# A change to a kernel

A Trainium2 kernel in raw Bass for eight cores. Each change is traced through the code before it is run; then its result is given, and at the end why.

## The inputs

From the reference program:

~~~python
kernel_name = 'mk_flamingo_gated_d2_seqx_r4_b06db5'
~~~

The reference program's inputs, by name, type and shape, before any split over the cores:

~~~text
x: float32 [16, 128, 256]
ctx_1024: float32 [16, 128, 256]
g_xattn: float32 [2]
g_ffn: float32 [2]
L0_xattn_W_Q: float32 [256, 1024]
L0_xattn_W_K: float32 [256, 1024]
L0_xattn_W_V: float32 [256, 1024]
L0_xattn_W_O: float32 [1024, 256]
L0_ffn_gate_w: float32 [32, 256]
L0_ffn_gate_up_w: float32 [32, 256, 256]
L0_ffn_down_w: float32 [32, 256, 128]
L1_xattn_Wq: float32 [256, 256]
L1_xattn_bq: float32 [256]
L1_xattn_Wk: float32 [256, 256]
L1_xattn_bk: float32 [256]
L1_xattn_Wv: float32 [256, 256]
L1_xattn_bv: float32 [256]
L1_ffn_router_w: float32 [4, 256]
L1_ffn_rn_g: float32 [256]
L1_ffn_rn_b: float32 [256]
L1_ffn_w1: float32 [4, 256, 512]
L1_ffn_ln_g: float32 [4, 512]
L1_ffn_ln_b: float32 [4, 512]
L1_ffn_w2: float32 [4, 512, 256]
L1_ffn_on_g: float32 [256]
L1_ffn_on_b: float32 [256]
~~~

## The kernel

This version passes the check below. Parts that the changes do not touch are left out, as marked.

~~~python
from contextlib import ExitStack
import concourse.bass as bass
from concourse import mybir
F32 = mybir.dt.float32
F32R = mybir.dt.float32r
ALU = mybir.AluOpType
ACT = mybir.ActivationFunctionType
AX_X = mybir.AxisListType.X
CORES = 8
P = 128
D = 256
KC = D // P
SEQS, SEQ = 16, 128
TILES = SEQS // CORES
TOK = TILES * SEQ
HEADS, DH = 16, 64
HD = HEADS * DH
CH = HD // P
UH = 8
UNITS = TILES * HEADS // UH
UC = UH // 2
EXPERTS, TOPK, XD = 32, 8, 128
UP = KC * 2 * XD
EW = UP + D
PAIRS = EXPERTS // 2
RAW_SLOTS = 3
SPLIT_SLOTS = 8
WK_PARTS, WQ_PARTS = ((0, 2), (2, 4), (4, 8)), ((0, 4), (4, 8))
H_SLOTS = 3
XA_AT = CH - 4
DENSE_FROM = 22
# ... lines 32 to 34 left out
EPS_LN = 1e-5
EPS_GATE = 1e-8
PASSES = ((0, 0), (0, 1), (1, 0))
NORMS = ([("A", 2)] + [(f"{n}{t}", 1) for n in "BCD" for t in range(TILES)] + [("R", 2)]
         + [(f"H{e}{t}", 1) for e in range(E1) for t in range(TILES)] + [(f"O{t}", 1) for t in range(TILES)])
NORM_NO = {name: n for n, (name, _) in enumerate(NORMS)}
NORM_AT = {name: sum(k for _, k in NORMS[:n]) for n, (name, _) in enumerate(NORMS)}
NORM_TILES = sum(k for _, k in NORMS)
SMALL = {"g": 4, "gate": KC * EXPERTS, "router": KC * E1, "bq": KC, "bk": KC, "rn_g": KC, "rn_b": KC,
         "ln_g": E1 * HC1, "ln_b": E1 * HC1, "bv": D, "on_g": D, "on_b": D}
RING_JOBS = ([f"K{c}" for c in range(CH)] + [f"Q{c}" for c in range(CH)] + [f"V{n}" for n in range(4)]
# ... lines 46 to 48 left out
def program(nc, dram):
    with ExitStack() as stack:
        def sb(name, shape, dt=F32, where=stack):
            return where.enter_context(nc.sbuf_tensor(name, shape, dt))
        def pair(name, shape, where=stack):
            return [sb(f"{name}_hi", shape, F32R, where), sb(f"{name}_lo", shape, F32R, where)]
        def bank(name):
            return stack.enter_context(nc.psum_tensor(name, [P, 512], F32))
        def sems(names):
            return [stack.enter_context(nc.semaphore(n)) for n in names.split()]
# ... lines 59 to 75 left out
        rmean = sb("rmean", [P, TILES])
        ones, warm = sb("ones", [P, P]), sb("warm", [P, 2])
        small = sb("small", [P, sum(SMALL.values())])
        vec, at = {}, 0
# ... lines 80 to 98 left out
            kT, qT = (sb(n, [P, CH, TOK], F32, a) for n in ("kT", "qT"))
            oT_hi = sb("oT_hi", [P, CH, TOK], F32R, a)
            v, vs = (sb(n, [P, TILES, HD], F32, a) for n in ("v", "vs"))
            probs = sb("probs", [P, TILES, HEADS, SEQ], F32, a)
        with ExitStack() as over_a:
            wo_hi = sb("wo_hi", [P, CH, D], F32R, over_a)
            wq_lo, wv_lo = (sb(f"{n}_lo", [P, KC, HD], F32R, over_a) for n in ("wq", "wv"))
            wo_lo = sb("wo_lo", [P, CH, D], F32R, over_a)
            for n in ("kT", "qT"):
                sb(f"under_{n}", [P, CH, TOK], F32, over_a)
            cw = {n: sb(n, [P, KC, D], F32, over_a) for n in ("ak_raw", "av_raw")}
            sb("under_oT", [P, CH * TOK - 2 * KC * D], F32, over_a)
            for n in ("v", "vs"):
                sb(f"under_{n}", [P, TILES, HD], F32, over_a)
            wq_hi, wv_hi = (sb(f"{n}_hi", [P, KC, HD], F32R, over_a) for n in ("wq", "wv"))
        with ExitStack() as over_wq:
            sb("under_wk", [P, KC, HD], F32, over_wq)
            oT_lo = sb("oT_lo", [P, CH, TOK], F32R, over_wq)
        wq, wv, wo_parts, oT_parts = [wq_hi, wq_lo], [wv_hi, wv_lo], [wo_hi, wo_lo], [oT_hi, oT_lo]
        with ExitStack() as d:
            wd_raw = {n: sb(f"{n}_raw", [P, E1, KC * H1], F32, d) for n in ("w1", "w2")}
            w1 = pair("w1", [P, E1, KC * H1], d)
            z = sb("z", [P, 2, TILES, H1], F32, d)
            a32 = sb("a32", [P, 4, 2, TOK], F32, d)
            oacc, xb, oz, out = (sb(n, [P, TILES, D], F32, d) for n in ("oacc", "xb", "oz", "outs"))
            stack.push(d.pop_all())
        with ExitStack() as b:
            moe_raw = sb("moe_raw", [P, RAW_SLOTS, 2, EW], F32, b)
            moe = pair("moe", [P, SPLIT_SLOTS, EW], b)
            silu, h32 = (sb(n, [P, 2, TOK], F32, b) for n in ("silu", "h32"))
            hx = pair("hx", [P, H_SLOTS, TOK], b)
        with ExitStack() as c:
            xcT = sb("xcT", [P, KC, TOK], F32, c)
            cp, cpT = (sb(n, [P, TILES, P], F32, c) for n in ("cp", "cpT"))
            xdT = pair("xdT", [P, KC, TOK], c)
            w2 = pair("w2", [P, E2S, HC1 * D], c)
            ax = pair("ax", [P, 4, 2, TOK], c)
            stack.push(c.pop_all())
        ring = [bank(f"ring{n}") for n in range(2)]
        sc = [bank(f"sc{n}") for n in range(4)]
        py = [bank(f"py{n}") for n in range(2)]
        ctx_in, x_in, wv_in, wo_in, cw_in, aq_in, small_in, wd_in, out_done = sems(
            "ctx_in x_in wv_in wo_in cw_in aq_in small_in wd_in out_done")
        wk_in, wq_in = (sems(" ".join(f"{n}_in{c}" for c, _ in parts)) for n, parts in (("wk", WK_PARTS), ("wq", WQ_PARTS)))
        moe_in = sems(" ".join(f"moe_in{n}" for n in range(RAW_SLOTS)))
        const_done, tg_done, job_done, warm_done = sems("const_done tg_done job_done warm_done")
        st_done, mv_done, ve_done, rstd_done, shift_done, xn_done = sems("st_done mv_done ve_done rstd_done shift_done xn_done")
        ctx_hi, ctx_lo, xa_turned, xa_hi, wv_high, wv_split, wo_high, wo_split, c_hi, c_lo = sems(
            "ctx_high ctx_split xa_turned xa_hi wv_high wv_split wo_high wo_split c_hi c_lo")
        o_hi = sems("o_hi0 o_hi1 o_hi2 o_hi3")
        wq_split = sems("wq_split0 wq_split1")
        wq_high = sems("wq_high0 wq_high1")
        kq_out, xa_out, v_out, s_done, neg_done, exp_done, rinv_done, vs_done, pv_done, o_out, o_done, xa_upd = sems(
            "kq_out xa_out v_out s_done neg_done exp_done rinv_done vs_done pv_done o_out o_done xa_upd")
        xb_hi, xb_lo, gate_hi, gate_lo, blog_done, bex_done, b_step, share_done = sems(
            "xb_hi xb_lo gate_hi gate_lo blog_done bex_done b_step share_done")
        whi_done, wlo_done, g_done, u_done, silu_done, h32_done, hhi_done, hlo_done, down_done, y_done = sems(
            "whi_done wlo_done g_done u_done silu_done h32_done hhi_done hlo_done down_done y_done")
        ckv_out, bq_done, xc_out, cs_done, cneg_done, cexp_done, cinv_done, coef_done, cp_out, cu_done, xc_upd = sems(
            "ckv_out bq_done xc_out cs_done cneg_done cexp_done cinv_done coef_done cp_out cu_done xc_upd")
        wd_hi, wd_lo, xd_hi, xd_lo, rscaled_done, rg_hi, rg_lo, rsum_done, rmean_done, rshift_done, dlogits_done, dlog_done, dex_done, d_step = sems(
            "wd_hi wd_lo xd_hi xd_lo rscaled_done rg_hi rg_lo rsum_done rmean_done rshift_done dlogits_done dlog_done dex_done d_step")
        w2_hi, w2_lo, ax_hi, ax_lo, hid_done, z_done, a32_done, second_done, oacc_done, fold_done, oz_done, out_ready = sems(
            "w2_high w2_split ax_high ax_split hid_done z_done a32_done second_done oacc_done fold_done oz_done out_ready")
        job_no = {name: n for n, name in enumerate(RING_JOBS)}
        taken = {f"K{c}": (kq_out, c + 1) for c in range(CH)} | {f"Q{c}": (kq_out, CH + c + 1) for c in range(CH)}
        taken |= {f"V{n}": (v_out, n + 1) for n in range(4)} | {"XB0": (xb_lo, 1), "XB1": (xb_lo, 2)}
        taken |= {"CK0": (ckv_out, 1), "CK1": (ckv_out, 2), "CM0": (ckv_out, 3), "CM1": (ckv_out, 4), "CV0": (ckv_out, 5), "CV1": (ckv_out, 6), "RS": (rsum_done, 1), "LG": (blog_done, 1), "L": (dlogits_done, TILES)}
        for t in range(TILES):
            taken |= {f"XC{t}": (xc_out, t + 1), f"CP{t}": (cp_out, t + 1),
                      f"XD{t}": (xd_lo, t + 1)}
        taken |= {f"Z{e}{h}": (a32_done, 4 * e + 2 * h + 2) for e in range(E1) for h in range(2)}
        def bank_of(name):
            return ring[job_no[name] % 2]
        def done_value(name):
            return job_no[name] + 1
        def at_tile(t):
            return slice(t * P, t * P + P)
        def query_part(n):
            return slice(None), slice(None), slice(WQ_PARTS[n][0] * P, WQ_PARTS[n][1] * P)
        def attended_bank(u):
            return sc[0] if u == UNITS - 1 else py[0]
        def second_bank(e, t):
            return sc[0][:, 0:D] if (e, t) == (E1 - 1, 1) else py[e % 2][:, t * D:t * D + D]
        def down_bank(e, t):
            return (*py, *ring)[(e + t * (e == EXPERTS - 1)) % 4][:, t * D:t * D + D]
        def unit(u):
            return u * UH // HEADS, u * UC % CH
        CONSTS = 4
        block = stack.enter_context(nc.Block())
        @block.sync
        def _(sp):
            for name, parts, sem in (("wk", WK_PARTS, wk_in), ("wq", WQ_PARTS, wq_in)):
                for (c0, c1), landed in zip(parts, sem):
                    sp.dma_start(w[name][:, :, c0 * P:c1 * P], dram[name][:, :, c0 * P:c1 * P]).then_inc(landed, 16)
                    if landed is wk_in[1]:
                        sp.dma_start(x[:, :, :], dram["x"]).then_inc(x_in, 16)
            sp.dma_start(small[:, :], dram["small"]).then_inc(small_in, 16)
            sp.dma_start(w["wv"][:, :, :], dram["wv"]).then_inc(wv_in, 16)
            sp.dma_start(wo[:, :, :], dram["wo"]).then_inc(wo_in, 16)
            for n in cw:
                sp.dma_start(cw[n][:, :, :], dram[n.removesuffix("_raw")]).then_inc(cw_in, 16)
            sp.dma_start(aq[:, :, :], dram["aq"]).then_inc(aq_in, 16)
            for p in range(PAIRS):
                if p >= RAW_SLOTS:
                    sp.wait_ge(wlo_done, 2 * (p - RAW_SLOTS) + 2)
                sp.dma_start(moe_raw[:, p % RAW_SLOTS, :, :], dram["moe"][p, :, :, :]).then_inc(moe_in[p % RAW_SLOTS], 16)
                if p == RAW_SLOTS + 3:
                    sp.wait_ge(o_done, TILES)
                    for n in ("w1", "w2"):
                        sp.dma_start(wd_raw[n][:, :, :], dram[n]).then_inc(wd_in, 16)
            for t in range(TILES):
                sp.wait_ge(out_ready, t + 1)
                sp.dma_start(dram["out"][:, t, :], out[:, t, :]).then_inc(out_done, 16)
            sp.wait_ge(out_done, 16 * TILES)
        @block.gpsimd
        def _(pool):
            pool.memset(ones[:, :], 1.0).then_inc(const_done, 1)
            pool.memset(ident[:, :], 0.0).then_inc(const_done, 1)
            pool.memset(neghalf[:, :], -0.5).then_inc(const_done, 1)
# ... lines 219 to 221 left out
            def rsqrt(name):
                pool.wait_ge(ve_done, NORM_NO[name] + 1)
                n, k = NORM_AT[name], dict(NORMS)[name]
                pool.tensor_tensor(rstd[:, n:n + k], ve[:, n:n + k], neghalf[:, 0:k], ALU.pow).then_inc(rstd_done, 1)
            def weights_lo(e):
                pool.wait_ge(whi_done, e + 1)
                s = e % SPLIT_SLOTS
                pool.tensor_tensor(moe[1][:, s, :], moe_raw[:, e // 2 % RAW_SLOTS, e % 2, :], moe[0][:, s, :].bitcast(F32),
                                   ALU.subtract).then_inc(wlo_done, 1)
            def dense_lo(e):
                pool.wait_ge(wd_hi, e + 1)
                pool.tensor_tensor(w1[1][:, e, :], wd_raw["w1"][:, e, :], w1[0][:, e, :].bitcast(F32), ALU.subtract).then_inc(wd_lo, 1)
# ... lines 234 to 248 left out
            def second_lo(e):
                pool.wait_ge(w2_hi, e + 1)
                pool.tensor_tensor(w2[1][:, e, :], wd_raw["w2"][:, e, :], w2[0][:, e, :].bitcast(F32), ALU.subtract).then_inc(w2_lo, 1)
# ... lines 252 to 259 left out
        def _(act):
            act.dma_start(ctxT[:, :, :], dram["ctxT"]).then_inc(ctx_in, 16)
            def weights_hi(e):
                act.wait_ge(moe_in[e // 2 % RAW_SLOTS], 16 * (e // 2 // RAW_SLOTS + 1))
                if e >= SPLIT_SLOTS:
                    act.wait_ge(down_done, TILES * (e - SPLIT_SLOTS + 1))
                act.activation(moe[0][:, e % SPLIT_SLOTS, :], moe_raw[:, e // 2 % RAW_SLOTS, e % 2, :], ACT.Copy).then_inc(whi_done, 1)
            def exps(u):
                b, c0 = unit(u)
                act.wait_ge(neg_done, u + 1)
                for j in range(2):
                    for c in range(UC):
                        ins = act.activation(probs[:, b, 2 * (c0 + c) + j, :], sc[2 * (u % 2) + j][:, at_tile(c)], ACT.Exp,
                                             bias=neg[:, u, c, j:j + 1], accum_out=sums[:, u, c, j:j + 1])
                ins.then_inc(exp_done, 1)
            def x_hi(name, dst, t, sem):
                act.wait_ge(job_done, done_value(name))
                act.activation(dst[0][:, :, at_tile(t)], bank_of(name)[:, 0:D].rearrange("p (k n) -> p k n", k=KC),
                               ACT.Copy).then_inc(sem, 1)
            for c in range(CH):
                if c == CH - 2:
                    act.wait_ge(wq_in[1], 16)
                    act.activation(wq[0][query_part(1)], w["wq"][query_part(1)], ACT.Copy).then_inc(wq_high[1], 1)
                if c == XA_AT:
                    act.wait_ge(xa_turned, 1)
                    act.activation(xaT[0][:, :, :], sc[0][:, :].rearrange("p (k n) -> p k n", k=KC), ACT.Copy).then_inc(xa_hi, 1)
                act.wait_ge(job_done, done_value(f"K{c}"))
                act.activation(kT[:, c, :], bank_of(f"K{c}")[:, 0:TOK], ACT.Copy).then_inc(kq_out, 1)
            for c in range(CH):
                act.wait_ge(job_done, done_value(f"Q{c}"))
                act.activation(qT[:, c, :], bank_of(f"Q{c}")[:, 0:TOK], ACT.Copy, scale=DH ** -0.5).then_inc(kq_out, 1)
            act.wait_ge(small_in, 16)
            act.activation(tg[:, :], graw, ACT.Tanh).then_inc(tg_done, 1)
            act.activation(gate[0][:, :, :], gate_raw, ACT.Copy).then_inc(gate_hi, 1)
            ahead = iter(range(SPLIT_SLOTS))
            for u in range(UNITS):
                if u == 0:
                    weights_hi(next(ahead))
                    weights_hi(next(ahead))
                if u == 2:
                    act.wait_ge(job_done, done_value("V3"))
                exps(u)
            act.wait_ge(const_done, CONSTS)
            act.activation(warm[:, 0:1], neghalf[:, 0:1], ACT.Silu).then_inc(warm_done, 1)
            weights_hi(next(ahead))
            for u in range(UNITS // 2, UNITS):
                b, c0 = unit(u)
                act.wait_ge(pv_done, u + 1)
                act.activation(oT_parts[0][:, c0:c0 + UC, at_tile(b)], attended_bank(u)[:, :].rearrange("p (c n) -> p c n", c=UC),
                               ACT.Copy).then_inc(o_hi[u], 1)
            for e in ahead:
                weights_hi(e)
            for t in range(TILES):
                x_hi(f"XB{t}", xbT, t, xb_hi)
            for e in range(EXPERTS):
                act.wait_ge(g_done, e + 1)
                if e >= 2:
                    act.wait_ge(h32_done, e - 1)
                act.activation(silu[:, e % 2, :], sc[e % 2][:, 0:TOK], ACT.Silu).then_inc(silu_done, 1)
                if e + SPLIT_SLOTS - 2 >= SPLIT_SLOTS and e + SPLIT_SLOTS - 2 < EXPERTS:
                    weights_hi(e + SPLIT_SLOTS - 2)
                act.wait_ge(h32_done, e + 1)
                if e >= H_SLOTS:
                    act.wait_ge(down_done, TILES * (e - H_SLOTS + 1))
                act.activation(hx[0][:, e % H_SLOTS, :], h32[:, e % 2, :], ACT.Copy).then_inc(hhi_done, 1)
                if e == 1:
                    act.wait_ge(blog_done, 1)
                    act.activation(bex[:, :, :], blog[:, :, :], ACT.Exp).then_inc(bex_done, 1)
                if 0 <= e - DENSE_FROM < E1:
                    n = e - DENSE_FROM
                    act.wait_ge(wd_in, 32)
                    act.activation(w1[0][:, n, :], wd_raw["w1"][:, n, :], ACT.Copy).then_inc(wd_hi, 1)
            act.activation(warm[:, 1:2], neghalf[:, 0:1], ACT.Exp).then_inc(warm_done, 1)
            def second_hi(e):
                act.wait_ge(down_done, TILES * EXPERTS)
                act.activation(w2[0][:, e, :], wd_raw["w2"][:, e, :], ACT.Copy).then_inc(w2_hi, 1)
            second_hi(0)
            second_hi(1)
            for t in range(TILES):
                act.wait_ge(job_done, done_value(f"XC{t}"))
                act.activation(xcT[:, :, at_tile(t)], bank_of(f"XC{t}")[:, 0:D].rearrange("p (k n) -> p k n", k=KC),
                               ACT.Copy).then_inc(xc_out, 1)
            for t in range(TILES):
                act.wait_ge(cneg_done, t + 1)
                act.activation(cp[:, t, :], sc[t][:, 0:P], ACT.Exp, bias=cneg[:, t:t + 1],
                               accum_out=csums[:, t:t + 1]).then_inc(cexp_done, 1)
            for t in range(TILES):
                act.wait_ge(job_done, done_value(f"CP{t}"))
                act.activation(cpT[:, t, :], bank_of(f"CP{t}")[:, 0:P], ACT.Copy).then_inc(cp_out, 1)
            second_hi(2)
            for t in range(TILES):
                x_hi(f"XD{t}", xdT, t, xd_hi)
            def normalise(e):
                for t in range(TILES):
                    n, at = e * TILES + t, NORM_AT[f"H{e}{t}"]
                    act.wait_ge(shift_done, n + 1)
                    if e >= 2:
                        act.wait_ge(job_done, done_value(f"Z{e - 2}1"))
                    act.activation(z[:, e % 2, t, :], sc[n % 4][:, :], ACT.Identity, scale=rstd[:, at:at + 1],
                                   bias=shift[:, at:at + 1]).then_inc(z_done, 1)
            def relu(e):
                for h in range(2):
                    name, n = f"Z{e}{h}", 2 * e + h
                    act.wait_ge(job_done, done_value(name))
                    if n >= 4:
                        act.wait_ge(ax_lo, n - 3)
                    for c in range(2):
                        k = e * HC1 + 2 * h + c
                        act.activation(a32[:, n % 4, c, :], bank_of(name)[:, c * TOK:c * TOK + TOK], ACT.Relu,
                                       scale=vec["ln_g"][:, k:k + 1], bias=vec["ln_b"][:, k:k + 1]).then_inc(a32_done, 1)
# ... lines 370 to 378 left out
        def _(dve):
            def moments(name, src, ready=None):
                n, k = NORM_AT[name], dict(NORMS)[name]
                for t in range(k):
                    if ready is not None:
                        dve.wait_ge(*ready(t))
                    dve.bn_stats(stats[:, n + t, :], src(t)).then_inc(st_done, 1)
                for t in range(k):
                    dve.wait_ge(st_done, n + t + 1)
                    dve.bn_aggr(mv[:, n + t, :], stats[:, n + t, :]).then_inc(mv_done, 1)
                dve.wait_ge(mv_done, n + k)
                dve.tensor_scalar(ve[:, n:n + k], mv[:, n:n + k, 1], EPS_LN, None, ALU.add).then_inc(ve_done, 1)
            def normed(name, dst, src, sem):
                dve.wait_ge(rstd_done, NORM_NO[name] + 1)
                for t in range(dict(NORMS)[name]):
                    n = NORM_AT[name] + t
                    dve.tensor_scalar(dst(t), src(t), mv[:, n, 0:1], rstd[:, n:n + 1], ALU.subtract, ALU.mult).then_inc(sem, 1)
            def x_lo(name, src, t, hi, lo, dst):
                dve.wait_ge(hi, t + 1)
                dve.tensor_tensor(dst[1][:, :, at_tile(t)], src, dst[0][:, :, at_tile(t)].bitcast(F32), ALU.subtract).then_inc(lo, 1)
            def halves(name):
                return bank_of(name)[:, 0:D].rearrange("p (k n) -> p k n", k=KC)
            dve.memset(dex[:, :, :], -1.0).then_inc(d_step, 1)
            dve.wait_ge(x_in, 16)
            moments("A", lambda t: x[:, t, :])
            normed("A", lambda t: xn[:, t, :], lambda t: x[:, t, :], xn_done)
            def query_weights_lo(n):
                at = query_part(n)
                dve.wait_ge(wq_high[n], 1)
                dve.tensor_tensor(wq[1][at], w["wq"][at], wq[0][at].bitcast(F32), ALU.subtract).then_inc(wq_split[n], 1)
# ... lines 409 to 411 left out
            dve.wait_ge(xa_hi, 1)
            dve.tensor_tensor(xaT[1][:, :, :], sc[0][:, :].rearrange("p (k n) -> p k n", k=KC), xaT[0][:, :, :].bitcast(F32),
                              ALU.subtract).then_inc(xa_out, 1)
            query_weights_lo(1)
# ... lines 416 to 423 left out
            def c_weights_split():
                dve.wait_ge(cw_in, 16 * len(cw))
                for n, (parts, raw) in enumerate(((ak, cw["ak_raw"]), (av, cw["av_raw"]))):
                    dve.tensor_copy(parts[0][:, :, :], raw[:, :, :]).then_inc(c_hi, 1)
                    dve.wait_ge(c_hi, n + 1)
                    dve.tensor_tensor(parts[1][:, :, :], raw[:, :, :], parts[0][:, :, :].bitcast(F32), ALU.subtract).then_inc(c_lo, 1)
            def minus_max(u):
                dve.wait_ge(s_done, u + 1)
                for j in range(2):
                    ins = dve.tensor_reduce(neg[:, u, :, j], sc[2 * (u % 2) + j][:, :].rearrange("p (c n) -> p c n", c=UC), AX_X,
                                            ALU.max, negate=True)
                ins.then_inc(neg_done, 1)
            def values_out(n):
                t, half = n // 2, n % 2
                dve.wait_ge(job_done, done_value(f"V{n}"))
                dve.tensor_copy(v[:, t, half * 512:half * 512 + 512], bank_of(f"V{n}")[:, :]).then_inc(v_out, 1)
            def scale_values(u):
                b, c0 = unit(u)
                dve.wait_ge(exp_done, u + 1)
                dve.reciprocal(rinv[:, u, :, :], sums[:, u, :, :]).then_inc(rinv_done, 1)
                dve.wait_ge(rinv_done, u + 1)
                dve.wait_ge(v_out, u + 1)
                at = slice(c0 * P, (c0 + UC) * P)
                dve.tensor_tensor(vs[:, b, at].rearrange("p (h n) -> p h n", h=UH), v[:, b, at].rearrange("p (h n) -> p h n", h=UH),
                                  rinv[:, u, :, :].rearrange("p c j -> p (c j)").unsqueeze(2).broadcast_to([P, UH, DH]),
                                  ALU.mult).then_inc(vs_done, 1)
            def attended_out(u):
                b, c0 = unit(u)
                at = (slice(None), slice(c0, c0 + UC), at_tile(b))
                values = attended_bank(u)[:, :].rearrange("p (c n) -> p c n", c=UC)
                if b == 0:
                    dve.wait_ge(pv_done, u + 1)
                    dve.tensor_copy(oT_parts[0][at], values).then_inc(o_hi[u], 1)
                dve.wait_ge(o_hi[u], 1)
                dve.tensor_tensor(oT_parts[1][at], values, oT_parts[0][at].bitcast(F32), ALU.subtract).then_inc(o_out, 1)
            def add_attention(b):
                dve.wait_ge(o_done, b + 1)
                dve.scalar_tensor_tensor(x[:, b, :], py[1][:, b * D:b * D + D], tg[:, 0:1], x[:, b, :],
                                         ALU.mult, ALU.add).then_inc(xa_upd, 1)
                moments(f"B{b}", lambda _: x[:, b, :], lambda _: (xa_upd, b + 1))
            def c_keys(c):
                dve.wait_ge(job_done, done_value(f"CK{c}"))
                dve.tensor_scalar(ckT[:, c, :], bank_of(f"CK{c}")[:, 0:TOK], vec["bk"][:, c:c + 1], None, ALU.add).then_inc(ckv_out, 1)
            def c_queries_keys(c):
                dve.wait_ge(job_done, done_value(f"CM{c}"))
                dve.tensor_scalar(cmT[:, c, :], bank_of(f"CM{c}")[:, 0:TOK], D ** -0.5, None, ALU.mult).then_inc(ckv_out, 1)
            def c_values(t):
                dve.wait_ge(job_done, done_value(f"CV{t}"))
                dve.tensor_tensor(cv[:, t, :], bank_of(f"CV{t}")[:, 0:D], vec["bv"], ALU.add).then_inc(ckv_out, 1)
            def x_b(b):
                normed(f"B{b}", lambda _: xn[:, b, :], lambda _: x[:, b, :], xn_done)
            dve.wait_ge(small_in, 16)
            c_weights_split()
            for n, by in enumerate(("rn_g", "rn_b")):
                dve.tensor_tensor(rscaled[:, :, n, :], router, vec[by].unsqueeze(2).broadcast_to([P, KC, E1]), ALU.mult
                                  ).then_inc(rscaled_done, 1)
            dve.wait_ge(rscaled_done, 2)
# ... lines 481 to 484 left out
            for n in ("on_g", "on_b"):
                dve.tensor_scalar(vec[n], vec[n], tg[:, 3:4], None, ALU.mult).then_inc(fold_done, 1)
            dve.wait_ge(gate_hi, 1)
            dve.tensor_tensor(gate[1][:, :, :], gate_raw, gate[0][:, :, :].bitcast(F32), ALU.subtract).then_inc(gate_lo, 1)
            dve.tensor_scalar(bq_wide[:, :, :], vec["bq"].unsqueeze(2).broadcast_to([P, KC, P]), D ** -0.5, None, ALU.mult
                              ).then_inc(bq_done, 1)
            minus_max(0)
# ... lines 492 to 520 left out
            def step(ins, sem=b_step):
                steps[0] += 1
                ins.then_inc(sem, 1)
                dve.wait_ge(sem, steps[0])
            def over(a, n):
                return a[:, :].unsqueeze(2).broadcast_to([P, TILES, n])
            def routing():
                dve.wait_ge(job_done, done_value("LG"))
                logits = bank_of("LG")[:, 0:TILES * EXPERTS].rearrange("p (t e) -> p t e", e=EXPERTS)
                step(dve.tensor_reduce(bneg[:, :], logits, AX_X, ALU.max, negate=True))
                dve.tensor_tensor(blog[:, :, :], logits, over(bneg, EXPERTS), ALU.add).then_inc(blog_done, 1)
            def largest():
                dve.wait_ge(bex_done, 1)
                for t in range(TILES):
                    ins = dve.max(btop[:, t, :], bex[:, t, :])
                step(ins)
                for t in range(TILES):
                    ins = dve.match_replace(brest[:, t, :], btop[:, t, :], bex[:, t, :], -1.0)
                step(ins)
            def over_sum():
                step(dve.tensor_reduce(btotal[:, :], btop[:, :, :], AX_X, ALU.add))
                step(dve.reciprocal(binv[:, :], btotal[:, :]))
                step(dve.tensor_scalar(binv[:, :], binv[:, :], tg[:, 2:3], None, ALU.mult))
            def shares():
                step(dve.scalar_tensor_tensor(share[:, :, :], brest[:, :, :], 0.0, bex[:, :, :], ALU.is_lt, ALU.mult))
                step(dve.tensor_tensor(share[:, :, :], share[:, :, :], over(binv, EXPERTS), ALU.mult))
            def add_expert(e, t):
                dve.wait_ge(down_done, TILES * e + (t + 1 if e == EXPERTS - 1 else TILES))
                if e:
                    dve.wait_ge(y_done, TILES * (e - 1) + t + 1)
                dve.scalar_tensor_tensor(x[:, t, :], down_bank(e, t), share[:, t, e:e + 1], x[:, t, :],
                                         ALU.mult, ALU.add).then_inc(y_done, 1)
            for e in range(EXPERTS):
                dve.wait_ge(silu_done, e + 1)
                dve.wait_ge(u_done, e + 1)
                if e >= 2:
                    dve.wait_ge(hlo_done, e - 1)
                dve.tensor_tensor(h32[:, e % 2, :], silu[:, e % 2, :], sc[2 + e % 2][:, 0:TOK], ALU.mult).then_inc(h32_done, 1)
                if e == 2:
                    largest()
                elif e == 3:
                    shares()
                elif e == 4:
                    add_expert(0, 1)
                elif e == 5:
                    add_expert(2, 0)
                elif e == EXPERTS - 1:
                    add_expert(e - 1, 0)
                elif e > 5:
                    add_expert(e - 3, 1)
                dve.wait_ge(hhi_done, e + 1)
                dve.tensor_tensor(hx[1][:, e % H_SLOTS, :], h32[:, e % 2, :], hx[0][:, e % H_SLOTS, :].bitcast(F32),
                                  ALU.subtract).then_inc(hlo_done, 1)
                if e == 0:
                    routing()
                elif e == 2:
                    over_sum()
                elif e == 3:
                    add_expert(0, 0)
                elif e == 4:
                    add_expert(1, 0)
                    add_expert(1, 1)
                elif e == 5:
                    add_expert(2, 1)
                    add_expert(3, 0)
                elif e == EXPERTS - 1:
                    add_expert(e - 1, 1)
                elif e > 5:
                    add_expert(e - 2, 0)
                if e == EXPERTS - 2:
                    add_expert(e - 2, 1)
                    add_expert(e - 1, 0)
                    add_expert(e - 1, 1)
            for t in range(TILES):
                add_expert(EXPERTS - 1, t)
            for t in range(TILES):
                moments(f"C{t}", lambda _: x[:, t, :], lambda _: (y_done, TILES * (EXPERTS - 1) + t + 1))
            for t in range(TILES):
                normed(f"C{t}", lambda _: xn[:, t, :], lambda _: x[:, t, :], xn_done)
            for t in range(TILES):
                dve.wait_ge(cs_done, t + 1)
                dve.tensor_reduce(cneg[:, t:t + 1], sc[t][:, 0:P], AX_X, ALU.max, negate=True).then_inc(cneg_done, 1)
            for t in range(TILES):
                dve.wait_ge(cexp_done, t + 1)
                dve.reciprocal(cinv[:, t:t + 1], csums[:, t:t + 1]).then_inc(cinv_done, 1)
                dve.wait_ge(cinv_done, t + 1)
                dve.tensor_scalar(coef[:, t:t + 1], cinv[:, t:t + 1], tg[:, 1:2], None, ALU.mult).then_inc(coef_done, 1)
            for t in range(TILES):
                dve.wait_ge(coef_done, t + 1)
                dve.wait_ge(cu_done, t + 1)
                dve.scalar_tensor_tensor(x[:, t, :], py[t][:, 0:D], coef[:, t:t + 1], x[:, t, :],
                                         ALU.mult, ALU.add).then_inc(xc_upd, 1)
                moments(f"D{t}", lambda _: x[:, t, :], lambda _: (xc_upd, t + 1))
            for t in range(TILES):
# ... lines 615 to 618 left out
            def hidden_moments(e):
                for t in range(TILES):
                    n = e * TILES + t
                    moments(f"H{e}{t}", lambda _: sc[n % 4][:, :], lambda _: (hid_done, n + 1))
            def hidden_shift(e):
                for t in range(TILES):
                    n = NORM_AT[f"H{e}{t}"]
                    dve.wait_ge(rstd_done, NORM_NO[f"H{e}{t}"] + 1)
                    dve.scalar_tensor_tensor(shift[:, n:n + 1], mv[:, n, 0:1], -1.0, rstd[:, n:n + 1], ALU.mult, ALU.mult
                                             ).then_inc(shift_done, 1)
            hidden_moments(0)
# ... lines 630 to 635 left out
            dve.wait_ge(rstd_done, NORM_NO["R"] + 1)
            dve.scalar_tensor_tensor(rmean[:, :], mv[:, r:r + TILES, 0], -1.0, rstd[:, r:r + TILES], ALU.mult, ALU.mult
                                     ).then_inc(rmean_done, 1)
            dve.wait_ge(rmean_done, 1)
            for t in range(TILES):
                dve.scalar_tensor_tensor(rshift[:, t, :], rsums[:, 0, :], rmean[:, t:t + 1], rsums[:, 1, :], ALU.mult, ALU.add
                                         ).then_inc(rshift_done, 1)
            hidden_shift(1)
            dve.wait_ge(rshift_done, TILES)
            dve.wait_ge(job_done, done_value("L"))
            for t in range(TILES):
                dve.scalar_tensor_tensor(dlogits[:, t, :], bank_of("L")[:, t * E1:t * E1 + E1], rstd[:, r + t:r + t + 1],
                                         rshift[:, t, :], ALU.mult, ALU.add).then_inc(dlogits_done, 1)
            dve.wait_ge(dlogits_done, TILES)
            steps[0] = 1
            step(dve.tensor_reduce(dneg[:, :], dlogits[:, :, :], AX_X, ALU.max, negate=True), d_step)
            dve.tensor_tensor(dlog[:, :, 0:E1], dlogits[:, :, :], over(dneg, E1), ALU.add).then_inc(dlog_done, 1)
            dve.wait_ge(dex_done, 1)
# ... lines 654 to 661 left out
            step(dve.tensor_reduce(dtop2[:, :], dtop[:, :, 0:2], AX_X, ALU.add), d_step)
            step(dve.scalar_tensor_tensor(dden[:, :], dz[:, :], EPS_GATE, dtop2[:, :], ALU.mult, ALU.add), d_step)
            step(dve.reciprocal(dinv[:, :], dden[:, :]), d_step)
            step(dve.scalar_tensor_tensor(dw[:, :, :], drest[:, :, 0:E1], 0.0, dex[:, :, 0:E1], ALU.is_lt, ALU.mult), d_step)
            step(dve.tensor_tensor(dw[:, :, :], dw[:, :, :], over(dinv, E1), ALU.mult), d_step)
            def add_second(e, tiles=range(TILES)):
                for t in tiles:
                    dve.wait_ge(second_done, 2 * e + (t + 1 if e == E1 - 1 else 2))
                    if e:
                        dve.wait_ge(oacc_done, TILES * (e - 1) + t + 1)
                    y = second_bank(e, t)
                    if e == 0:
                        ins = dve.tensor_scalar(oacc[:, t, :], y, dw[:, t, e:e + 1], None, ALU.mult)
                    else:
                        ins = dve.scalar_tensor_tensor(oacc[:, t, :], y, dw[:, t, e:e + 1], oacc[:, t, :], ALU.mult, ALU.add)
                    ins.then_inc(oacc_done, 1)
            def hidden_split(e):
                for n in (2 * e, 2 * e + 1):
                    s = n % 4
                    dve.wait_ge(a32_done, 2 * n + 2)
                    if n >= 4:
                        dve.wait_ge(second_done, n - 3)
                    dve.tensor_copy(ax[0][:, s, :, :], a32[:, s, :, :]).then_inc(ax_hi, 1)
                    dve.wait_ge(ax_hi, n + 1)
                    dve.tensor_tensor(ax[1][:, s, :, :], a32[:, s, :, :], ax[0][:, s, :, :].bitcast(F32), ALU.subtract).then_inc(ax_lo, 1)
# ... lines 687 to 694 left out
            add_second(1)
            add_second(2)
            dve.wait_ge(fold_done, 3)
            for t in range(TILES):
                n = NORM_AT[f"O{t}"]
                add_second(E1 - 1, (t,))
                moments(f"O{t}", lambda _: oacc[:, t, :], lambda _: (oacc_done, TILES * (E1 - 1) + t + 1))
                dve.scalar_tensor_tensor(oz[:, t, :], oacc[:, t, :], mv[:, n, 0:1], vec["on_g"],
                                         ALU.subtract, ALU.mult).then_inc(oz_done, 1)
                dve.wait_ge(rstd_done, NORM_NO[f"O{t}"] + 1)
                dve.wait_ge(oz_done, t + 1)
                dve.scalar_tensor_tensor(out[:, t, :], oz[:, t, :], rstd[:, n:n + 1], xb[:, t, :], ALU.mult, ALU.add).then_inc(out_ready, 1)
        @block.tensor
        def _(pe):
            def turn(name):
                n = job_no[name]
                if n >= 2:
                    pe.wait_ge(*taken[RING_JOBS[n - 2]])
                return bank_of(name)
            def product32(out, stationary, moving, chunks):
                for k in range(chunks):
                    ins = pe.matmul(out, stationary(k), moving(k), start=k == 0, stop=k == chunks - 1)
                return ins
            def product(out, stationary, moving, chunks):
                for k in range(chunks):
                    for n, (p, q) in enumerate(PASSES):
                        ins = pe.matmul(out, stationary(p, k), moving(q, k), start=k == 0 and n == 0,
                                        stop=k == chunks - 1 and n == 2)
                return ins
            def keep_warm(n):
                for _ in range(n):
                    pe.matmul(sc[3][:, 0:P], ones[:, :], ones[:, :], start=True, stop=True)
            def transposed(name, src, t):
                out = turn(name)
                for k in range(KC):
                    ins = pe.transpose(out[:, at_tile(k)], src[:, t, k * P:k * P + P], ident[:, :])
                ins.then_inc(job_done, 1)
            pe.wait_ge(const_done, 1)
            keep_warm(8)
            pe.wait_ge(ctx_in, 16)
            def keys(c):
                for (c0, _), landed in zip(WK_PARTS, wk_in):
                    if c == c0:
                        pe.wait_ge(landed, 16)
                product32(turn(f"K{c}")[:, 0:TOK], lambda k: w["wk"][:, k, c * P:c * P + P], lambda k: ctxT[:, k, :],
                          KC).then_inc(job_done, 1)
            for c in range(XA_AT):
                keys(c)
            pe.wait_ge(const_done, CONSTS)
            pe.wait_ge(xn_done, TILES)
            out = sc[0]
            for k in range(KC):
                for t in range(TILES):
                    ins = pe.transpose(out[:, k * TOK + t * P:k * TOK + t * P + P], xn[:, t, k * P:k * P + P], ident[:, :])
            ins.then_inc(xa_turned, 1)
            for c in range(XA_AT, CH):
                keys(c)
            pe.wait_ge(xa_out, 1)
            for c in range(CH):
                for n, (c0, _) in enumerate(WQ_PARTS):
                    if c == c0:
# ... lines 756 to 758 left out
            def scores(u):
                b, c0 = unit(u)
                pe.wait_ge(kq_out, CH + c0 + UC)
                if u >= 2:
                    pe.wait_ge(exp_done, u - 1)
                for c in range(UC):
                    for j in range(2):
                        lanes = slice(DH * j, DH * j + DH)
                        ins = pe.matmul(sc[2 * (u % 2) + j][:, at_tile(c)], kT[lanes, c0 + c, at_tile(b)], qT[lanes, c0 + c, at_tile(b)],
                                        start=True, stop=True)
                ins.then_inc(s_done, 1)
            def values(n):
                t, half = n // 2, n % 2
                product(turn(f"V{n}")[:, :], lambda p, k: ctx[p][:, k, at_tile(t)], lambda q, k: wv[q][:, k, half * 512:half * 512 + 512],
                        KC).then_inc(job_done, 1)
            def attended(u):
                b, c0 = unit(u)
                pe.wait_ge(vs_done, u + 1)
                if 0 < u < UNITS - 1:
                    pe.wait_ge(o_out, u)
                for c in range(UC):
                    for j in range(2):
                        h = 2 * (c0 + c) + j
                        ins = pe.matmul(attended_bank(u)[DH * j:DH * j + DH, at_tile(c)], vs[:, b, h * DH:h * DH + DH], probs[:, b, h, :],
                                        start=True, stop=True)
                ins.then_inc(pv_done, 1)
            def outs(b):
                if b:
                    pe.wait_ge(xa_upd, b)
                for c in range(CH):
                    if c % UC == 0:
                        pe.wait_ge(o_out, 2 * b + c // UC + 1)
                    for n, (p, q) in enumerate(PASSES):
                        ins = pe.matmul(py[1][:, b * D:b * D + D], oT_parts[p][:, c, at_tile(b)], wo_parts[q][:, c, :],
                                        start=c == 0 and n == 0, stop=c == CH - 1 and n == 2)
                ins.then_inc(o_done, 1)
            def c_keys(c):
                product(turn(f"CK{c}")[:, 0:TOK], lambda p, k: ak[p][:, k, c * P:c * P + P], lambda q, k: ctx[q][:, k, :],
                        KC).then_inc(job_done, 1)
            def c_queries_keys(c):
                out = turn(f"CM{c}")
                pe.wait_ge(ckv_out, KC)
                product32(out[:, 0:TOK], lambda k: aq[:, k, c * P:c * P + P], lambda k: ckT[:, k, :], KC).then_inc(job_done, 1)
# ... lines 802 to 819 left out
            pe.wait_ge(aq_in, 16)
            c_queries_keys(0)
            def x_b(t):
                pe.wait_ge(xn_done, NORM_AT[f"B{t}"] + 1)
                transposed(f"XB{t}", xn, t)
            def c_values(t):
                product(turn(f"CV{t}")[:, 0:D], lambda p, k: ctx[p][:, k, at_tile(t)], lambda q, k: av[q][:, k, :], KC).then_inc(job_done, 1)
            outs(1)
            c_queries_keys(1)
            x_b(0)
            out = turn("RS")
            pe.wait_ge(rscaled_done, 2)
            product32(out[:, 0:2 * E1], lambda k: ones[:, :], lambda k: rscaled[:, k, :, :].rearrange("p n e -> p (n e)"),
                      KC).then_inc(job_done, 1)
            c_values(0)
            keep_warm(2)
            x_b(1)
            c_values(1)
            pe.wait_ge(xb_lo, TILES)
            def router_logits():
                out = turn("LG")
                pe.wait_ge(gate_lo, 1)
                for t in range(TILES):
                    ins = product(out[:, t * EXPERTS:t * EXPERTS + EXPERTS], lambda p, k: xbT[p][:, k, at_tile(t)],
                                  lambda q, k: gate[q][:, k, :], KC)
                ins.then_inc(job_done, 1)
            def gate_up(e):
                pe.wait_ge(wlo_done, e + 1)
                s = e % SPLIT_SLOTS
                if e >= 2:
                    pe.wait_ge(h32_done, e - 1)
                for half, out, sem in ((0, sc[e % 2], g_done), (1, sc[2 + e % 2], u_done)):
                    product(out[:, 0:TOK], lambda p, k: moe[p][:, s, (2 * k + half) * XD:(2 * k + half) * XD + XD],
                            lambda q, k: xbT[q][:, k, :], KC).then_inc(sem, 1)
            def down(e):
                s = e % SPLIT_SLOTS
                pe.wait_ge(hlo_done, e + 1)
                if e >= 4:
                    pe.wait_ge(y_done, TILES * (e - 3))
                elif e >= 2:
                    pe.wait_ge(*taken["CV1"])
                    pe.wait_ge(*taken["LG"])
                for t in range(TILES):
                    if e == EXPERTS - 1 and t:
                        pe.wait_ge(y_done, TILES * (e - 2))
                    product(down_bank(e, t), lambda p, _: hx[p][:, e % H_SLOTS, at_tile(t)],
                            lambda q, _: moe[q][:, s, UP:EW], 1).then_inc(down_done, 1)
            for e in range(EXPERTS):
                gate_up(e)
                if e == 0:
                    router_logits()
                if 2 <= e < EXPERTS - 1:
                    down(e - 2)
                if e >= EXPERTS - 2:
                    down(e - 1)
            pe.wait_ge(h32_done, EXPERTS)
            keep_warm(1)
            down(EXPERTS - 1)
            keep_warm(2)
            pe.wait_ge(bq_done, 1)
            pe.wait_ge(ckv_out, 6)
            for t in range(TILES):
                for k in range(KC):
                    pe.matmul(sc[t][:, 0:P], bq_wide[:, k, :], ckT[:, k, at_tile(t)], start=k == 0, stop=False)
            keep_warm(5)
            for t in range(TILES):
                pe.wait_ge(xn_done, NORM_AT[f"C{t}"] + 1)
                transposed(f"XC{t}", xn, t)
            for t in range(TILES):
                pe.wait_ge(xc_out, t + 1)
                for k in range(KC):
                    ins = pe.matmul(sc[t][:, 0:P], xcT[:, k, at_tile(t)], cmT[:, k, at_tile(t)], start=False, stop=k == KC - 1)
                ins.then_inc(cs_done, 1)
            keep_warm(2)
            for t in range(TILES):
                out = turn(f"CP{t}")
                pe.wait_ge(cexp_done, t + 1)
                pe.transpose(out[:, 0:P], cp[:, t, :], ident[:, :]).then_inc(job_done, 1)
            for t in range(TILES):
                pe.wait_ge(cp_out, t + 1)
                pe.matmul(py[t][:, 0:D], cpT[:, t, :], cv[:, t, :], start=True, stop=True).then_inc(cu_done, 1)
            keep_warm(9)
            for t in range(TILES):
                pe.wait_ge(xn_done, NORM_AT[f"D{t}"] + 1)
                transposed(f"XD{t}", xn, t)
            def hidden(e):
                for t in range(TILES):
                    n = e * TILES + t
                    if e == 0:
                        pe.wait_ge(xd_lo, t + 1)
                    pe.wait_ge(wd_lo, e + 1)
                    if n >= 4:
                        pe.wait_ge(z_done, n - 3)
                    product(sc[n % 4][:, :], lambda p, k: xdT[p][:, k, at_tile(t)], lambda q, k: w1[q][:, e, k * H1:k * H1 + H1],
                            KC).then_inc(hid_done, 1)
            def turned(e):
                for h in range(2):
                    out = turn(f"Z{e}{h}")
                    for t in range(TILES):
                        pe.wait_ge(z_done, TILES * e + t + 1)
                        for c in range(2):
                            at = (2 * h + c) * P
                            ins = pe.transpose(out[:, c * TOK + t * P:c * TOK + t * P + P], z[:, e % 2, t, at:at + P], ident[:, :])
                    ins.then_inc(job_done, 1)
            def second(e):
                if e >= 2:
                    pe.wait_ge(oacc_done, TILES * (e - 1))
                for c in range(HC1):
# ... lines 928 to 932 left out
                    for t in range(TILES):
                        for k, (p, q) in enumerate(PASSES):
                            ins = pe.matmul(second_bank(e, t), ax[p][:, n % 4, c % 2, at_tile(t)], w2[q][:, e, c * D:c * D + D],
                                            start=c == 0 and t == 0 and k == 0, stop=c == HC1 - 1 and k == len(PASSES) - 1,
                                            skip_group_check=True)
                    if c % 2:
                        ins.then_inc(second_done, 1)
            def second_last():
                e = E1 - 1
                pe.wait_ge(oacc_done, TILES * (e - 1))
                for t in range(TILES):
                    for c in range(HC1):
                        n = 2 * e + c // 2
                        pe.wait_ge(a32_done, 2 * n + c % 2 + 1)
                        ins = pe.matmul(second_bank(e, t), a32[:, n % 4, c % 2, at_tile(t)], wd_raw["w2"][:, e, c * D:c * D + D],
                                        start=c == 0, stop=c == HC1 - 1)
                    ins.then_inc(second_done, 1)
            keep_warm(2)
            hidden(0)
            hidden(1)
# ... lines 953 to 967 left out
def kernel(**inputs):
# ... lines 969 to 971 left out
    def rows(a):
        a = np.asarray(a)
        return a.reshape(-1, P, *a.shape[1:]).swapaxes(0, 1)
    x, ctx = (np.asarray(inputs[n]).reshape(CORES, TOK, D) for n in ("x", "ctx_1024"))
    every, small = {}, {"g": np.concatenate([inputs["g_xattn"], inputs["g_ffn"]])}
# ... lines 977 to 998 left out
    for core in range(CORES):
# ... lines 1000 to 1002 left out
    dram = {n: nc.dram_tensor(n, a.shape, F32, kind="ExternalInput").ap() for n, a in maps[0].items()}
    dram = {n.removeprefix("in_"): a for n, a in dram.items()}
    dram["out"] = nc.dram_tensor("out", (P, TILES, D), F32, kind="ExternalOutput").ap()
    program(nc, dram)
    results = run_bass_kernel_spmd(nc, maps, core_ids=list(range(CORES))).results
    return np.concatenate([r["out"].swapaxes(0, 1) for r in results])
~~~

## The check

Each version is built for the chip and then run in the instruction-level simulator with its race detector on. The run must end, and the outputs must be finite and agree with the reference within bounds. A version can fail by a data race, a semaphore race, a deadlock, NaN or inf, wrong values, a read of memory that it has not written, or a refusal by the build. The simulator fills memory that was never written with NaN and refuses most reads of bytes that still belong to an earlier tile.

## Change 1, to the kernel above

~~~diff
--- before.py
+++ after.py
@@ -125,7 +125,7 @@
         with ExitStack() as b:
             moe_raw = sb("moe_raw", [P, RAW_SLOTS, 2, EW], F32, b)
             moe = pair("moe", [P, SPLIT_SLOTS, EW], b)
-            silu, h32 = (sb(n, [P, 2, TOK], F32, b) for n in ("silu", "h32"))
+            silu = sb("silu", [P, 2, TOK], F32, b)
             hx = pair("hx", [P, H_SLOTS, TOK], b)
         with ExitStack() as c:
             xcT = sb("xcT", [P, KC, TOK], F32, c)
@@ -180,6 +180,8 @@
             return sc[0] if u == UNITS - 1 else py[0]
         def second_bank(e, t):
             return sc[0][:, 0:D] if (e, t) == (E1 - 1, 1) else py[e % 2][:, t * D:t * D + D]
+        def h_bank(e):
+            return sc[2 + e % 2][:, TOK:2 * TOK]
         def down_bank(e, t):
             return (*py, *ring)[(e + t * (e == EXPERTS - 1)) % 4][:, t * D:t * D + D]
         def unit(u):
@@ -321,7 +323,7 @@
                 act.wait_ge(h32_done, e + 1)
                 if e >= H_SLOTS:
                     act.wait_ge(down_done, TILES * (e - H_SLOTS + 1))
-                act.activation(hx[0][:, e % H_SLOTS, :], h32[:, e % 2, :], ACT.Copy).then_inc(hhi_done, 1)
+                act.activation(hx[0][:, e % H_SLOTS, :], h_bank(e), ACT.Copy).then_inc(hhi_done, 1)
                 if e == 1:
                     act.wait_ge(blog_done, 1)
                     act.activation(bex[:, :, :], blog[:, :, :], ACT.Exp).then_inc(bex_done, 1)
@@ -555,7 +557,7 @@
                 dve.wait_ge(u_done, e + 1)
                 if e >= 2:
                     dve.wait_ge(hlo_done, e - 1)
-                dve.tensor_tensor(h32[:, e % 2, :], silu[:, e % 2, :], sc[2 + e % 2][:, 0:TOK], ALU.mult).then_inc(h32_done, 1)
+                dve.tensor_tensor(h_bank(e), silu[:, e % 2, :], sc[2 + e % 2][:, 0:TOK], ALU.mult).then_inc(h32_done, 1)
                 if e == 2:
                     largest()
                 elif e == 3:
@@ -569,7 +571,7 @@
                 elif e > 5:
                     add_expert(e - 3, 1)
                 dve.wait_ge(hhi_done, e + 1)
-                dve.tensor_tensor(hx[1][:, e % H_SLOTS, :], h32[:, e % 2, :], hx[0][:, e % H_SLOTS, :].bitcast(F32),
+                dve.tensor_tensor(hx[1][:, e % H_SLOTS, :], h_bank(e), hx[0][:, e % H_SLOTS, :].bitcast(F32),
                                   ALU.subtract).then_inc(hlo_done, 1)
                 if e == 0:
                     routing()
@@ -721,9 +723,9 @@
                         ins = pe.matmul(out, stationary(p, k), moving(q, k), start=k == 0 and n == 0,
                                         stop=k == chunks - 1 and n == 2)
                 return ins
-            def keep_warm(n):
+            def keep_warm(n, bank=3):
                 for _ in range(n):
-                    pe.matmul(sc[3][:, 0:P], ones[:, :], ones[:, :], start=True, stop=True)
+                    pe.matmul(sc[bank][:, 0:P], ones[:, :], ones[:, :], start=True, stop=True)
             def transposed(name, src, t):
                 out = turn(name)
                 for k in range(KC):
@@ -846,9 +848,9 @@
             def gate_up(e):
                 pe.wait_ge(wlo_done, e + 1)
                 s = e % SPLIT_SLOTS
-                if e >= 2:
-                    pe.wait_ge(h32_done, e - 1)
                 for half, out, sem in ((0, sc[e % 2], g_done), (1, sc[2 + e % 2], u_done)):
+                    if e >= 2:
+                        pe.wait_ge((h32_done, hlo_done)[half], e - 1)
                     product(out[:, 0:TOK], lambda p, k: moe[p][:, s, (2 * k + half) * XD:(2 * k + half) * XD + XD],
                             lambda q, k: xbT[q][:, k, :], KC).then_inc(sem, 1)
             def down(e):
@@ -873,7 +875,7 @@
                 if e >= EXPERTS - 2:
                     down(e - 1)
             pe.wait_ge(h32_done, EXPERTS)
-            keep_warm(1)
+            keep_warm(1, 2)
             down(EXPERTS - 1)
             keep_warm(2)
             pe.wait_ge(bq_done, 1)
~~~

### Trace

1. The hunks, in diff order.
 - The SBUF buffer `h32` goes; `silu` stays at [P, 2, 256] and `hx` moves down 2 KiB per partition.
 - New `h_bank(e)` is `sc[2 + e % 2][:, 256:512]`, the upper half of the bank that holds the up product.
 - ACT's copy into `hx[0]` reads `h_bank(e)`.
 - DVE's multiply writes `h_bank(e)`.
 - DVE's subtraction into `hx[1]` reads `h_bank(e)`.
 - `keep_warm` gains a bank argument, default 3.
 - `gate_up`: the gate half waits on `h32_done`, the up half now on `hlo_done`, both at `e - 1`.
 - The warm matmul before the last `down` goes to `sc[2]`.

2. Layout. In `b`: `moe_raw` takes 3*2*768*4 = 18432 bytes, the `moe` pair 2*8*768*4 = 49152, `silu` 2048. So `hx` starts at offset 69632 instead of 71680 and ends at 75776. `c` is laid over `b`. Could `hx` now lie under a `c` tensor written too early? `E2S` is in a left-out line, but `second_hi` waits `down_done` 2*32 before any `w2` write. The writes to `xcT` and later follow in the same phase, after the last experts' sums. All `down` products have then read `hx`. No dependence on the offset remains, and space only shrinks.

3. Operand rules. Multiply: inputs `silu` (SBUF) and `sc[..][:, 0:256]` (PSUM), output PSUM fp32. Only one tensor input is in PSUM, and the write is 4-byte, which the Trainium skill's PSUM page allows for VectorE. Subtraction: `h_bank` in PSUM, `hx[0]` in SBUF, output SBUF. ACT reads PSUM fp32. GpSimd does not touch `h_bank`. Columns 256:512 end exactly at 2 KiB, and 0:256 of the up product is disjoint from them. Legal.

4. Who writes `h_bank` before its reads? DVE writes, `h32_done` reaches e+1, ACT does `act.wait_ge(h32_done, e + 1)` and reads; ACT raises `hhi_done` to e+1, DVE waits that and reads for `hlo`. DVE's own write is ordered before its `hlo` read through the ACT round trip. Initialisation and order hold for every e.

5. Is there a bank conflict between PE and DVE or ACT on `sc[2 + e % 2]`?
 - e=0: u(0) goes to `sc[2]`; DVE touches the bank only after `u_done` 1. ACT's read follows.
 - e=1 uses `sc[3]`, while ACT and DVE work on `sc[2]`.
 - e=2: the gate half writes `sc[0]` after `h32_done` 1, which implies silu(0) has read that bank. The up half writes `sc[2]` only after `hlo_done` 1, so the multiply, ACT's copy and the subtraction of expert 0 are all over.
 - e=16: up waits `hlo_done` 15, meaning hlo(14), the last user of `sc[2]`.
 - e=31: waits 30, hlo(29), the last user of `sc[3]`.
 The moved wait is exactly what the longer life of the bank needs. Between h32(e) and hlo(e), DVE's other PSUM reads are `down_bank`s or the `LG` ring, not `sc`. Thus ACT's copy meets no DVE access in its bank.

6. Overwrites of `h_bank` itself: h32(e+2) writes the same columns. DVE keeps `if e >= 2: dve.wait_ge(hlo_done, e - 1)`, so hlo(e) and, behind it, ACT's copy are complete. For the first use, scores for units 1 and 3 used `sc[2]` and `sc[3]`; `attended(3)` waits `vs_done` 4, which follows `exp_done` 4, long before `gate_up(0)` on PE. Their readers are finished.

7. Written bits. Each up product starts with `start=True`, which clears bits over the whole bank but leaves data, and no live h is there at that moment (step 5). No matmul accumulates into columns 256:512 during this phase. DVE's write neither needs nor changes the bits.

8. Does the later wait close a cycle? `gate_up(e)` up half needs hlo(e-2).
 - hhi(e-2) needs `down_done` 2*(e-4), i.e. down(e-5), and first, in ACT order, `weights_hi(e+4)`, which waits `down_done` 2*(e-3), i.e. down(e-4). PE issued down(e-3) at step e-1, so both are behind it.
 - hlo(e-2) follows `add_expert(e-5, 1)`: down(e-5), behind too.
 - Early trips: hlo(2), needed by u(4), follows `largest()`, which needs `bex_done`; that needs routing after hlo(0) and `LG`, issued after `gate_up(0)`. hlo(4) needs down(0), issued at step 2; hlo(5) needs down(2), issued at step 4, before `gate_up(7)`.
 - Last: u(31) needs hlo(29), after `add_expert(26, 1)`. DVE at e=30 needs down(29), which PE issues at step 30 after `gate_up(30)`; down(29) needs only hlo(29) and earlier sums.
 down(30) needs hlo(30), which precedes those sums in DVE order. No cycle.

9. The warm matmul. After `h32_done` 32, `keep_warm(1, 2)` writes `sc[2][:, 0:128]`. Could ACT or DVE still read h(30) there? PE ran `down(30)` at step 31, with `pe.wait_ge(hlo_done, 31)`. That covers hlo(30) and ACT's copy behind it. Meanwhile h(31) sits in `sc[3]`, which a warm matmul there would have hit; bank 2 avoids it. The next `keep_warm(2)` uses `sc[3]` after `down(31)` waited `hlo_done` 32, so h(31) is finished.

10. Later users: `hidden` writes `sc[2]` and `sc[3]` with full-width starts well after that point, and the c-phase scores use `sc[0]` and `sc[1]`, whose silu readers precede `h32_done` 32. The partly left-out tail after `hidden(1)` shows no printed use of `h32`. Semaphore increments are unchanged: each of `h32_done`, `hhi_done`, `hlo_done` has one producer engine, and the new PE wait of e-1 is followed by `down(e-2)` waiting the same value.

11. Weighing. Values are the same fp32 product, stored in PSUM instead of SBUF, so accuracy is unaffected. The riskiest new access is the warm matmul into `sc[2]`, closed by `pe.wait_ge(hlo_done, e + 1)` in `down(30)`; the next is the up half of `gate_up`, closed by its `hlo_done` wait. No fault was found on any engine, so the forecast is a pass.

Verdict before the run: it passes the check (chance of passing: 91 in 100).

### Result

The version passed the check. It also gave the right result on a Trainium2 chip.

## Why change 1 passed

A near version failed with a data race:

~~~text
PsumBankConflict: PSUM bank conflict (core 0): PE WRITE(sc0) and the earlier Activation READ(sc0) both use PSUM bank 2, partitions 0-31, and nothing orders them: the earlier instruction is Activation instruction #68 and engine PE is only synchronized with Activation instructions through #67.
Prior Instruction I-336 : ACT Activation wait:S[h32_done]>=1 out=[dt.float32r@hx_hi_set:[[768, 128], [1, 256]]] in=[dt.float32@sc0_set+256:[[512, 128], [1, 256]], 0, 1, 0] func=ActivationFunctionType.Copy  update:S[hhi_done]++1
[cut]
~~~

From that version to this one:

~~~diff
--- before.py
+++ after.py
@@ -182,5 +182,5 @@
             return sc[0][:, 0:D] if (e, t) == (E1 - 1, 1) else py[e % 2][:, t * D:t * D + D]
         def h_bank(e):
-            return sc[e % 2][:, TOK:2 * TOK]
+            return sc[2 + e % 2][:, TOK:2 * TOK]
         def down_bank(e, t):
             return (*py, *ring)[(e + t * (e == EXPERTS - 1)) % 4][:, t * D:t * D + D]
@@ -724,7 +724,7 @@
                                         stop=k == chunks - 1 and n == 2)
                 return ins
-            def keep_warm(n):
+            def keep_warm(n, bank=3):
                 for _ in range(n):
-                    pe.matmul(sc[3][:, 0:P], ones[:, :], ones[:, :], start=True, stop=True)
+                    pe.matmul(sc[bank][:, 0:P], ones[:, :], ones[:, :], start=True, stop=True)
             def transposed(name, src, t):
                 out = turn(name)
@@ -849,7 +849,7 @@
                 pe.wait_ge(wlo_done, e + 1)
                 s = e % SPLIT_SLOTS
-                if e >= 2:
-                    pe.wait_ge(h32_done, e - 1)
                 for half, out, sem in ((0, sc[e % 2], g_done), (1, sc[2 + e % 2], u_done)):
+                    if e >= 2:
+                        pe.wait_ge((h32_done, hlo_done)[half], e - 1)
                     product(out[:, 0:TOK], lambda p, k: moe[p][:, s, (2 * k + half) * XD:(2 * k + half) * XD + XD],
                             lambda q, k: xbT[q][:, k, :], KC).then_inc(sem, 1)
@@ -876,5 +876,5 @@
                     down(e - 1)
             pe.wait_ge(h32_done, EXPERTS)
-            keep_warm(1)
+            keep_warm(1, 2)
             down(EXPERTS - 1)
             keep_warm(2)
~~~

The most exposed line is the up half of `gate_up`. `h_bank(e)` shares a bank with the up product, so PE refills `sc[2 + e % 2]` at expert e+2, and `h32_done` shows only that DVE's multiply is over, not that ACT's copy or DVE's subtraction has read `h_bank`. `pe.wait_ge((h32_done, hlo_done)[half], e - 1)` makes the up half wait for `hlo_done`. The subtraction itself waits for `hhi_done`, so both readers are covered.

The near version put h in the gate bank, `sc[e % 2]`, and waited only on `h32_done`. Its message names ACT reading `sc0_set+256` after `S[h32_done]>=1`, the copy of expert 0, and a PE write to `sc0`. That write can only be the gate product of expert 2: it waits `h32_done` 1, and the first PE wait that covers the copy, in `down(0)`, comes after it. Three places differ, and each matters. With h still in the gate bank, the new gate half would still wait only on `h32_done`; with h in the up bank, the old wait would leave the up half open, and the old warm matmul into `sc[3]` after `h32_done` 32 would meet the readers of h(31) (none of these was run).

The rule is the PSUM page's and the message agrees: two engines on one bank and 32-partition quadrant collide even at disjoint columns. The near version on a chip: not run.

The trace in hindsight. The forecast was right. Step 5 decided it: `hlo_done` 1 before the up half of expert 2, 15 at expert 16 and 30 at expert 31 cover every earlier reader of the bank. A side remark is loose and another is false. Step 5, "DVE's other PSUM reads are `down_bank`s or the `LG` ring", names the ring needlessly: `routing()` runs after the subtraction of expert 0, so between multiply and subtraction only `down_bank`s are read. Step 10 is false where it says "the new PE wait of e-1 is followed by `down(e-2)`": at e = 31, `down(29)` was already issued at step 30, and `down(30)` follows, waiting 31. Neither touches the outcome. The pass settles the step 8 doubt about a cycle; the layout in step 2 rested partly on the left-out `E2S`.

To carry over. When an SBUF intermediate is moved into the unused columns of a PSUM bank that matmuls refill, check that PE's wait before the refill covers the intermediate's last reader, and not just its writer, because on trn2 disjoint columns of one bank and quadrant still collide.
